# A change to a kernel

A Trainium2 kernel in Tile for eight cores. Each change is traced through the code before it is run; then its result is given, and at the end why.

## The inputs

From the reference program:

~~~python
kernel_name = 'mk_seq_preln_d2_jaxref_r8_156705'
~~~

The reference program's inputs, by name, type and shape, before any split over the cores:

~~~text
L0_attn_x: bfloat16 [2, 512, 512]
L0_attn_Wq: bfloat16 [512, 512]
L0_attn_Wk: bfloat16 [512, 128]
L0_attn_Wv: bfloat16 [512, 128]
L0_attn_Wo: bfloat16 [512, 512]
L0_ffn_w1q: bfloat16 [1376, 128]
L0_ffn_a1: bfloat16 [2, 512]
L0_ffn_b1: bfloat16 [1376, 2]
L0_ffn_w3q: bfloat16 [1376, 128]
L0_ffn_a3: bfloat16 [2, 512]
L0_ffn_b3: bfloat16 [1376, 2]
L0_ffn_w2q: bfloat16 [512, 344]
L0_ffn_a2: bfloat16 [2, 1376]
L0_ffn_b2: bfloat16 [512, 2]
L1_attn_wq: bfloat16 [512, 4096]
L1_attn_wk: bfloat16 [512, 1024]
L1_attn_wv: bfloat16 [512, 1024]
L1_attn_wo: bfloat16 [4096, 512]
L1_ffn_w_gate_up: bfloat16 [2752, 512]
L1_ffn_w_down: bfloat16 [512, 1376]
~~~

## The kernel

This version passes the check below.

~~~python
import numpy as np
import ml_dtypes
import concourse.bass as bass
from concourse import mybir
A = mybir.AluOpType
AF = mybir.ActivationFunctionType
BF = mybir.dt.bfloat16
F32 = mybir.dt.float32
NPBF = ml_dtypes.bfloat16
ALL8 = ("core_a", "core_b", "hbm")
GROUPS = [list(range(8))]
NEG = -1.0e30
EPS = 1e-5
KO = [0, 512, 896, 1152]
def input_shard_spec():
    return {
        "L0_attn_x": ("core_a", None, None),
        "L1_attn_wq": (None, ALL8),
        "L1_attn_wk": (None, ALL8),
        "L1_attn_wv": (None, ALL8),
        "L1_ffn_w_gate_up": (ALL8, None),
        "L1_ffn_w_down": (ALL8, None),
    }
def _tables():
    t = np.arange(512, dtype=np.float32)
    inv0 = (1.0 / 500000.0 ** (np.arange(0, 16, 2, dtype=np.float32) / 16)).astype(np.float32)
    f0 = t[:, None] * inv0[None, :]
    c0, s0 = np.cos(f0), np.sin(f0)
    rope0 = np.concatenate([c0, c0, s0, -s0], axis=1).astype(np.float32)
    HD = 128
    inv = 1.0 / 500000.0 ** (np.arange(0, HD, 2, dtype=np.float64) / HD)
    wl = 2.0 * np.pi / inv
    smooth = (1024 / wl - 1.0) / (4.0 - 1.0)
    sc = np.where(wl > 1024.0, inv / 8.0, inv)
    mid = (wl <= 1024.0) & (wl >= 256.0)
    sc = np.where(mid, (1 - smooth) * inv / 8.0 + smooth * inv, sc).astype(np.float32)
    f1 = sc[:, None] * t[None, :]
    cos1 = np.concatenate([np.cos(f1), np.cos(f1)], axis=0)
    sin1 = np.concatenate([np.sin(f1), -np.sin(f1)], axis=0)
    own = np.zeros((8, 128, 32), np.float32)
    msk = np.zeros((8, 128, 128), np.float32)
    for c in range(8):
        j = c % 4
        for i in range(4):
            for r in range(32):
                own[c, i * 32 + r] = rope0[i * 128 + 32 * j + r]
        for r in range(32):
            row = np.where(np.arange(128) > 32 * j + r, NEG, 0.0)
            for h in range(4):
                msk[c, h * 32 + r] = row
    mask1 = np.where(np.arange(128)[None, :] > np.arange(128)[:, None], NEG, 0.0)
    return dict(
        rope0=rope0,
        own=own.reshape(1024, 32),
        msk=msk.reshape(1024, 128).astype(NPBF),
        cs1=np.stack([cos1, sin1], axis=1).reshape(128, 1024).astype(NPBF),
        cst=np.concatenate([np.eye(128), np.kron(np.ones((4, 4)), np.eye(32)), mask1], axis=1).astype(NPBF),
    )
def kernel(tc, ins, outs):
    nc = tc.nc
    out = outs[0]
    T = _tables()
    d_rope0 = nc.inline_tensor(T["rope0"], name="rope0_tab")
    d_own = nc.inline_tensor(T["own"], name="own_tab")
    d_msk = nc.inline_tensor(T["msk"], name="msk_tab")
    d_cs1 = nc.inline_tensor(T["cs1"], name="cs1_tab")
    d_cst = nc.inline_tensor(T["cst"], name="cst_tab")
    x = ins["L0_attn_x"]
    from contextlib import ExitStack
    with ExitStack() as es:
        es.enter_context(nc.allow_low_precision(reason="bf16 operands, fp32 accumulation"))
        es.enter_context(nc.allow_non_contiguous_dma(reason="tiny lora factors"))
        P = es.enter_context(tc.sbuf_pool(name="persist", bufs=1))
        W = es.enter_context(tc.sbuf_pool(name="work", bufs=2))
        psA = es.enter_context(tc.psum_pool(name="psA", bufs=3))
        psB = es.enter_context(tc.psum_pool(name="psB", bufs=2))
        psC = es.enter_context(tc.psum_pool(name="psC", bufs=2))
        psP = es.enter_context(tc.psum_pool(name="psP", bufs=1))
        def pA():
            return psA.tile([128, 512], F32, name="pA")
        def pB():
            return psB.tile([128, 512], F32, name="pB")
        def pC():
            return psC.tile([128, 512], F32, name="pC")
        def pCb():
            return psC.tile([128, 1024], BF, name="pC")
        def pP():
            return psP.tile([128, 512], F32, name="pP")
        def pPb():
            return psP.tile([128, 1024], BF, name="pP")
        pid = nc.partition_id()
        offj = (pid % 4) * 32
        xb = P.tile([128, 4, 512], BF, name="xb", tag="e0")
        xo = P.tile([128, 512], BF, name="xo")
        cst = P.tile([128, 384], BF, name="cst")
        ident, A32, mask1 = cst[:, 0:128], cst[:, 128:256], cst[:, 256:384]
        for i in range(4):
            eng = nc.sync if i % 2 == 0 else nc.scalar
            eng.dma_start(out=xb[:, i, :], in_=x[0, i * 128 : (i + 1) * 128, :])
        nc.scalar.dma_start(out=cst[:], in_=d_cst[:])
        wkv = P.tile([128, 4, 256], BF, name="wkv")
        nc.sync.dma_start(out=wkv[:, :, 0:128], in_=ins["L0_attn_Wk"].rearrange("(c p) d -> p c d", p=128))
        nc.scalar.dma_start(out=wkv[:, :, 128:256], in_=ins["L0_attn_Wv"].rearrange("(c p) d -> p c d", p=128))
        rope0 = P.tile([128, 4, 32], F32, name="rope0")
        nc.sync.dma_start(out=rope0[:], in_=d_rope0.rearrange("(i p) f -> p i f", p=128))
        wq0 = P.tile([128, 4, 512], BF, name="wq0", tag="e2")
        nc.sync.dma_start(out=wq0[:], in_=ins["L0_attn_Wq"].rearrange("(c p) d -> p c d", p=128))
        ropeo = P.tile([128, 32], F32, name="ropeo")
        nc.gpsimd.dma_start(out=ropeo[:], in_=d_own[bass.ds(pid * 128, 128), :])
        mt0 = P.tile([128, 512], BF, name="mt0")
        maskB = mt0[:, 384:512]
        nc.gpsimd.dma_start(out=maskB, in_=d_msk[bass.ds(pid * 128, 128), :])
        wgu_s = P.tile([128, 3, 512], BF, name="wgu_s", tag="k3")
        wgu = ins["L1_ffn_w_gate_up"]
        nc.sync.dma_start(out=wgu_s[:, 0:2, :], in_=wgu[0:256, :].rearrange("(t p) d -> p t d", p=128))
        nc.sync.dma_start(out=wgu_s[0:88, 2, :], in_=wgu[256:344, :])
        wd_s = P.tile([64, 1376], BF, name="wd_s", tag="k4")
        nc.sync.dma_start(out=wd_s[:], in_=ins["L1_ffn_w_down"][:, :])
        w13 = P.tile([128, 2, 11, 128], BF, name="w13", tag="e5")
        for g, nm in enumerate(("L0_ffn_w1q", "L0_ffn_w3q")):
            nc.sync.dma_start(out=w13[:, g, 0:10, :], in_=ins[nm][0:1280, :].rearrange("(t p) d -> p t d", p=128))
            nc.sync.dma_start(out=w13[0:96, g, 10, :], in_=ins[nm][1280:1376, :])
        w2s = P.tile([128, 4, 344], BF, name="w2s")
        nc.sync.dma_start(out=w2s[:], in_=ins["L0_ffn_w2q"].rearrange("(t p) f -> p t f", p=128))
        wo0 = P.tile([128, 4, 512], BF, name="wo0", tag="e3")
        wo0v = ins["L0_attn_Wo"].rearrange("(k h d) n -> k h d n", k=8, h=4)
        for k in range(8):
            nc.sync.dma_start(out=wo0[16 * k : 16 * k + 16, :, :], in_=wo0v[k].rearrange("h d n -> d h n"))
        a13 = P.tile([4, 512], BF, name="a13")
        b13 = P.tile([4, 2, 1376], BF, name="b13", tag="e4")
        nc.gpsimd.memset(b13[:], 0.0)
        for g, (na, nb) in enumerate((("L0_ffn_a1", "L0_ffn_b1"), ("L0_ffn_a3", "L0_ffn_b3"))):
            nc.sync.dma_start(out=a13[2 * g : 2 * g + 2, :], in_=ins[na][:, :])
            nc.sync.dma_start(out=b13[2 * g : 2 * g + 2, g, :], in_=ins[nb].rearrange("f c -> c f"))
        a2s = P.tile([2, 1376], BF, name="a2s")
        b2t = P.tile([2, 512], BF, name="b2t")
        nc.sync.dma_start(out=a2s[:], in_=ins["L0_ffn_a2"][:, :])
        nc.sync.dma_start(out=b2t[:], in_=ins["L0_ffn_b2"].rearrange("f c -> c f"))
        wq1 = P.tile([128, 4, 512], BF, name="wq1")
        nc.sync.dma_start(out=wq1[:], in_=ins["L1_attn_wq"].rearrange("(c p) d -> p c d", p=128))
        wkv1 = P.tile([128, 4, 256], BF, name="wkv1")
        nc.sync.dma_start(out=wkv1[:, :, 0:128], in_=ins["L1_attn_wk"].rearrange("(c p) d -> p c d", p=128))
        nc.sync.dma_start(out=wkv1[:, :, 128:256], in_=ins["L1_attn_wv"].rearrange("(c p) d -> p c d", p=128))
        cs1 = P.tile([128, 2, 512], BF, name="cs1")
        nc.sync.dma_start(out=cs1[:], in_=d_cs1.rearrange("p (c t) -> p c t", c=2))
        wo1t = P.tile([128, 32, 512], BF, name="wo1t")
        wov = ins["L1_attn_wo"].rearrange("(h p) n -> p h n", p=128)
        def wo1(hd):
            return wo1t[:, hd, :]
        half = P.tile([128, 4], F32, name="half")
        nc.vector.memset(half[:], -0.5)
        Kp = P.tile([128, 4, 8, 32], BF, name="Kp", tag="k0")
        nc.vector.memset(Kp[:], 0.0)
        nc.vector.memset(Kp[:, :, :, 16:17], -1.0)
        Qp = P.tile([128, 2, 4, 4, 32], BF, name="Qp", tag="k1")
        nc.vector.memset(Qp[:], 0.0)
        mp = P.tile([128, 2, 4, 128], BF, name="mp", tag="k2")
        nc.gpsimd.memset(mp[:], 0.0)
        Va = P.tile([128, 4, 8, 17], BF, name="Va")
        nc.gpsimd.memset(Va[:, :, :, 16:17], 1.0)
        nc.gpsimd.memset(mt0[:, 0:384], 0.0)
        mt1 = P.tile([128, 512], BF, name="mt1")
        Va1 = P.tile([128, 2, 4, 128], BF, name="Va1")
        def layernorm(src, dst):
            st = W.tile([128, 6], F32, name="st", bufs=4)
            mv = W.tile([128, 2], F32, name="mv", bufs=4)
            rs = W.tile([128, 1], F32, name="rs", bufs=4)
            nc.vector.bn_stats(out=st[:], in_=src)
            nc.vector.bn_aggr(out=mv[:], in_=st[:])
            nc.vector.tensor_scalar(rs[:], mv[:, 1:2], EPS, None, op0=A.add)
            nc.gpsimd.tensor_tensor(rs[:], rs[:], half[:, 0:1], op=A.pow)
            nc.vector.tensor_scalar(dst, src, mv[:, 0:1], rs[:], op0=A.subtract, op1=A.mult)
        def transpose4(src, dst, eng):
            pt = pCb()
            for c in range(4):
                nc.tensor.transpose(pt[:, c * 128 : (c + 1) * 128], src[:, c * 128 : (c + 1) * 128], ident)
            pv = pt[:, 0:512].rearrange("p (c t) -> p c t", c=4)
            if eng == "v":
                nc.vector.tensor_copy(dst, pv)
            else:
                nc.scalar.copy(dst, pv)
        xT = P.tile([128, 4, 512], BF, name="xT", tag="e1")
        xoT = P.tile([128, 4, 128], BF, name="xoT")
        KT = [P.tile([128, 512], BF, name=f"KT{g}") for g in range(2)]
        QT = [P.tile([128, 4, 4, 32], BF, name=f"QT{g}") for g in range(2)]
        QTa = [P.tile([128, 4, 4, 32], BF, name=f"QTa{g}") for g in range(2)]
        mv0 = P.tile([128, 4, 2], F32, name="mv0")
        rs0 = P.tile([128, 4], F32, name="rs0")
        for i2 in range(2):
            for i in (2 * i2, 2 * i2 + 1):
                st = W.tile([128, 6], F32, name="st", bufs=4)
                nc.vector.bn_stats(out=st[:], in_=xb[:, i, :])
                nc.vector.bn_aggr(out=mv0[:, i, :], in_=st[:])
            i = 2 * i2
            nc.vector.tensor_scalar(rs0[:, i : i + 2], mv0[:, i : i + 2, 1], EPS, None, op0=A.add)
            nc.gpsimd.tensor_tensor(rs0[:, i : i + 2], rs0[:, i : i + 2], half[:, 0:2], op=A.pow)
        for i2 in range(2):
            kv = pA()
            for ii in range(2):
                i = 2 * i2 + ii
                xn = W.tile([128, 512], BF, name="xn", tag="xn", bufs=3)
                nc.vector.tensor_scalar(xn[:], xb[:, i, :], mv0[:, i, 0:1], rs0[:, i : i + 1], op0=A.subtract, op1=A.mult)
                transpose4(xn, xT[:, :, i * 128 : (i + 1) * 128], "s")
                for c in range(4):
                    nc.tensor.matmul(kv[:, ii * 256 : ii * 256 + 256], lhsT=xT[:, c, i * 128 : (i + 1) * 128], rhs=wkv[:, c, :], start=(c == 0), stop=(c == 3))
            kvv = kv[:].rearrange("p (i v k d) -> p i v k d", i=2, v=2, k=8)
            t1 = W.tile([128, 512], F32, name="rt1", tag="f32", bufs=4)
            t2 = W.tile([128, 512], F32, name="rt2", tag="f32", bufs=4)
            t1v = t1[:, 0:256].rearrange("p (i k d) -> p i k d", i=2, k=8)
            t2v = t2[:, 0:256].rearrange("p (i k d) -> p i k d", i=2, k=8)
            tab = rope0[:, 2 * i2 : 2 * i2 + 2, :]
            nc.vector.tensor_tensor(t1v, kvv[:, :, 0], tab[:, :, 0:16].unsqueeze(2).to_broadcast([128, 2, 8, 16]), op=A.mult)
            nc.vector.tensor_tensor(t2v, kvv[:, :, 0], tab[:, :, 16:32].unsqueeze(2).to_broadcast([128, 2, 8, 16]), op=A.mult)
            kd = Kp[:, 2 * i2 : 2 * i2 + 2]
            nc.vector.tensor_tensor(kd[..., 0:8], t1v[..., 0:8], t2v[..., 8:16], op=A.add)
            nc.vector.tensor_tensor(kd[..., 8:16], t1v[..., 8:16], t2v[..., 0:8], op=A.add)
            nc.scalar.copy(Va[:, 2 * i2 : 2 * i2 + 2, :, 0:16], kvv[:, :, 1])
        jv = nc.vector.snap((nc.vector.partition_id() % 4) * 32)
        for c in range(4):
            nc.vector.tensor_copy(
                xoT[:, c, :].rearrange("p (i r) -> p i r", i=4),
                xT[:, c, :].rearrange("p (i t) -> p i t", i=4)[:, :, bass.ds(jv, 32)],
            )
        qps = pA()
        for c in range(4):
            nc.tensor.matmul(qps[:], lhsT=xoT[:, c, :], rhs=wq0[:, c, :], start=(c == 0), stop=(c == 3))
        qv = qps[:].rearrange("p (n d) -> p n d", n=32)
        t1 = W.tile([128, 512], F32, name="rt1", tag="f32", bufs=4)
        t2 = W.tile([128, 512], F32, name="rt2", tag="f32", bufs=4)
        t1v = t1[:].rearrange("p (n d) -> p n d", n=32)
        t2v = t2[:].rearrange("p (n d) -> p n d", n=32)
        nc.vector.tensor_tensor(t1v, qv, ropeo[:, 0:16].unsqueeze(1).to_broadcast([128, 32, 16]), op=A.mult)
        nc.vector.tensor_tensor(t2v, qv, ropeo[:, 16:32].unsqueeze(1).to_broadcast([128, 32, 16]), op=A.mult)
        for g in range(2):
            qd = Qp[:, g].rearrange("p h s d -> p s h d")
            w1 = t1v[:, 16 * g : 16 * g + 16, :].rearrange("p (s h) d -> p s h d", h=4)
            w2 = t2v[:, 16 * g : 16 * g + 16, :].rearrange("p (s h) d -> p s h d", h=4)
            nc.vector.tensor_tensor(qd[..., 0:8], w1[..., 0:8], w2[..., 8:16], op=A.add)
            nc.vector.tensor_tensor(qd[..., 8:16], w1[..., 8:16], w2[..., 0:8], op=A.add)
        for i in range(4):
            nc.gpsimd.dma_start(out=xo[32 * i : 32 * i + 32, :], in_=x[0, bass.ds(offj + i * 128, 32), :])
        nc.gpsimd.memset(mt1[:, 0:384], 0.0)
        nc.gpsimd.tensor_copy(mt1[:, 384:512], mask1)
        for g in range(2):
            pt = pCb()
            for i in range(4):
                nc.tensor.transpose(pt[:, i * 128 : (i + 1) * 128], Kp[:, i, 4 * g : 4 * g + 4, :], ident)
            nc.scalar.copy(KT[g][:], pt[:, 0:512])
            pq = pCb()
            for h in range(4):
                nc.tensor.transpose(pq[:, h * 128 : (h + 1) * 128], Qp[:, g, h, :, :], ident)
            nc.vector.tensor_copy(
                QT[g][:].rearrange("p i h r -> p h i r"),
                pq[:, 0:512].rearrange("p (h i r) -> p h i r", h=4, i=4),
            )
        def gather(dst, src, pattern):
            with tc.collective(replica_groups=GROUPS, shared_outs=[dst], sems=1) as cc:
                (recv,) = cc.sems
                n = cc.remote_dma_broadcast_einops(dst, src, remote_sem=recv, repeat=pattern)
                cc.wait_inc(recv, n, acquire=[dst])
        cn = P.tile([128, 4, 8, 16], BF, name="cn")
        for g in range(2):
            for i in range(4):
                N = (i + 1) * 128
                for s in range(4):
                    sp = pA()
                    nc.tensor.matmul(sp[:, 0:N], lhsT=QT[g][32 * s : 32 * s + 32, i, :, :], rhs=KT[g][32 * s : 32 * s + 32, 0:N], start=True, stop=True)
                    scr = W.tile([128, 512], BF, name="scr")
                    nc.vector.tensor_tensor_reduce(
                        out=scr[:, 0:N], in0=sp[:, 0:N], in1=mt0[:, 512 - N : 512], scale=1.0, scalar=-3.0e38,
                        op0=A.add, op1=A.max, accum_out=mp[:, g, i, 32 * s + 16 : 32 * s + 17],
                    )
            pm = pCb()
            for i in range(4):
                nc.tensor.transpose(pm[:, i * 128 : (i + 1) * 128], mp[:, g, i, :], ident)
            nc.vector.tensor_tensor(
                QTa[g][:].rearrange("p i h r -> p (i h r)"), QT[g][:].rearrange("p i h r -> p (i h r)"), pm[:, 0:512], op=A.add
            )
        pre1 = P.tile([128, 4, 344], BF, name="pre1")
        for c2 in range(2):
            pw = pPb()
            for cc in range(2):
                c = c2 * 2 + cc
                for t, M in enumerate((128, 128, 88)):
                    o = cc * 344 + t * 128
                    nc.tensor.transpose(pw[:, o : o + M], wgu_s[0:M, t, c * 128 : (c + 1) * 128], ident[0:M, 0:M])
            nc.scalar.copy(pre1[:, 2 * c2 : 2 * c2 + 2, :], pw[:, 0:688].rearrange("p (c f) -> p c f", c=2))
        pre1d = P.tile([128, 11, 64], BF, name="pre1d")
        nc.gpsimd.memset(pre1d[:, 10, :], 0.0)
        pw = pPb()
        for it in range(11):
            M = min(128, 1376 - it * 128)
            nc.tensor.transpose(pw[0:M, it * 64 : it * 64 + 64], wd_s[:, it * 128 : it * 128 + M], ident[0:64, 0:64])
        nc.scalar.mul(pre1d[:, 0:10, :], pw[:, 0:640].rearrange("p (c f) -> p c f", f=64), 0.5)
        nc.scalar.mul(pre1d[0:96, 10, :], pw[0:96, 640:704], 0.5)
        Wgu1 = P.tile([128, 4, 2752], BF, name="Wgu1")
        Wd1 = P.tile([128, 11, 512], BF, name="Wd1")
        with tc.collective(replica_groups=GROUPS, shared_outs=[Wgu1[:], Wd1[:]], sems=2) as cc:
            r1, r2 = cc.sems
            n1 = cc.remote_dma_broadcast_einops(Wgu1[:], pre1[:], remote_sem=r1, repeat="R p c f -> S p c (R f)")
            n2 = cc.remote_dma_broadcast_einops(Wd1[:], pre1d[:], remote_sem=r2, repeat="R p c f -> S p c (R f)")
            cc.wait_inc(r1, n1, acquire=[Wgu1[:]])
            cc.wait_inc(r2, n2, acquire=[Wd1[:]])
        w1T = P.tile([128, 2, 1376], BF, name="w1T")
        for g in range(2):
            for lo, hi in ((0, 8), (8, 11)):
                pw = pPb()
                for it in range(lo, hi):
                    M = min(128, 1376 - it * 128)
                    nc.tensor.transpose(pw[:, (it - lo) * 128 : (it - lo) * 128 + M], w13[0:M, g, it, :], ident[0:M, 0:M])
                n = min(hi * 128, 1376) - lo * 128
                nc.scalar.copy(w1T[:, g, lo * 128 : lo * 128 + n], pw[:, 0:n])
        w2T = P.tile([128, 3, 512], BF, name="w2T")
        pw = pPb()
        for t in range(2):
            for k in range(4):
                nc.tensor.transpose(pw[:, t * 512 + k * 128 : t * 512 + k * 128 + 128], w2s[:, k, t * 128 : t * 128 + 128], ident)
        nc.scalar.mul(w2T[:, 0:2, :], pw[:].rearrange("p (t n) -> p t n", t=2), 0.5)
        pw = pPb()
        for k in range(4):
            nc.tensor.transpose(pw[0:88, k * 128 : k * 128 + 128], w2s[:, k, 256:344], ident)
        for c in range(4):
            nc.tensor.transpose(pw[:, 512 + 4 * c : 516 + 4 * c], a13[:, c * 128 : c * 128 + 128], ident[0:4, 0:4])
        for q in range(4):
            for t, M in enumerate((128, 128, 88)):
                o = 528 + (q * 3 + t) * 2
                nc.tensor.transpose(pw[0:M, o : o + 2], a2s[:, q * 344 + t * 128 : q * 344 + t * 128 + M], ident[0:2, 0:2])
        nc.scalar.mul(w2T[0:88, 2, :], pw[0:88, 0:512], 0.5)
        aT = P.tile([128, 4, 4], BF, name="aT")
        nc.vector.tensor_copy(aT[:], pw[:, 512:528].rearrange("p (c f) -> p c f", c=4))
        a2T = P.tile([128, 4, 3, 2], BF, name="a2T")
        a2v = pw[:, 528:552].rearrange("p (q t f) -> p q t f", q=4, t=3)
        nc.vector.tensor_copy(a2T[:, :, 0:2, :], a2v[:, :, 0:2, :])
        nc.vector.tensor_copy(a2T[0:88, :, 2, :], a2v[0:88, :, 2, :])
        nc.sync.dma_start(out=wo1t[:, 0:16, :], in_=wov[:, 0:16, :])
        nc.sync.dma_start(out=wo1t[:, 16:32, :], in_=wov[:, 16:32, :])
        for g in range(2):
            PTs = []
            for s in range(4):
                PT = W.tile([128, 1280], BF, name="PT0", tag="PT", bufs=4)
                PTs.append(PT)
            for kt in range(4):
                N = 512 - 128 * kt
                for s in range(4):
                    st = pB()
                    nc.tensor.matmul(st[:, 0:N], lhsT=KT[g][32 * s : 32 * s + 32, kt * 128 : (kt + 1) * 128],
                                     rhs=QTa[g][32 * s : 32 * s + 32, kt:4, :, :], start=True, stop=False)
                    nc.tensor.matmul(st[:, 0:128], lhsT=mt0[32 * s : 32 * s + 32, 384:512], rhs=A32[32 * s : 32 * s + 32, :], start=False, stop=True)
                    nc.scalar.activation(PTs[s][:, KO[kt] : KO[kt] + N], st[:, 0:N], AF.Exp, scale=0.25)
            cp = pC()
            for s in range(4):
                for i in range(4):
                    o = (s * 4 + i) * 17
                    for kt in range(i + 1):
                        nc.tensor.matmul(cp[:, o : o + 17], lhsT=PTs[s][:, KO[kt] + (i - kt) * 128 : KO[kt] + (i - kt + 1) * 128],
                                         rhs=Va[:, kt, 4 * g + s, :], start=(kt == 0), stop=(kt == i))
            cpv = cp[:, 0:272].rearrange("p (s i d) -> p s i d", s=4, i=4)
            rec = W.tile([128, 4, 4, 1], F32, name="rec0")
            nc.vector.reciprocal(rec[:], cpv[:, :, :, 16:17])
            for s in range(4):
                nc.vector.tensor_tensor(cn[:, :, 4 * g + s, :], cpv[:, s, :, 0:16], rec[:, s, :, :].to_broadcast([128, 4, 16]), op=A.mult)
        pt = pCb()
        for i in range(4):
            nc.tensor.transpose(pt[:, i * 128 : (i + 1) * 128], cn[:, i, :, :], ident)
        cT = P.tile([128, 4, 4, 32], BF, name="cT")
        nc.vector.tensor_copy(cT[:].rearrange("p h i r -> p i h r"), pt[:, 0:512].rearrange("p (i h r) -> p i h r", i=4, h=4))
        op = pC()
        for h in range(4):
            nc.tensor.matmul(op[:], lhsT=cT[:, h, :, :], rhs=wo0[:, h, :], start=(h == 0), stop=(h == 3))
        x1 = P.tile([128, 512], F32, name="x1")
        nc.vector.tensor_tensor(x1[:], op[:], xo[:], op=A.add)
        def ffn(xin, xout, Wg, Wu, Wd, tag):
            xn = W.tile([128, 512], BF, name="xn", tag="xn", bufs=3)
            layernorm(xin, xn[:])
            xnT = W.tile([128, 4, 128], BF, name="fxT")
            transpose4(xn, xnT[:], "v")
            hT = P.tile([128, 11, 128], BF, name="hT", tag="k4")
            for b0 in range(0, 11, 4):
                tiles = list(range(b0, min(b0 + 4, 11)))
                gp, up = pA(), pB()
                for it in tiles:
                    M = min(128, 1376 - it * 128)
                    o = (it - b0) * 128
                    for (ps, Wm) in ((gp, Wg), (up, Wu)):
                        for c in range(4):
                            nc.tensor.matmul(ps[0:M, o : o + 128], lhsT=Wm[:, c, it * 128 : it * 128 + M], rhs=xnT[:, c, :], start=(c == 0), stop=(c == 3))
                full = [it for it in tiles if it < 10]
                parts = [(128, 0, len(full) * 128, b0)]
                if 10 in tiles:
                    parts.append((96, len(full) * 128, len(full) * 128 + 128, 10))
                for (M, lo, hi, it0) in parts:
                    th = W.tile([128, 512], F32, name="th", tag="f32", bufs=4)
                    nc.scalar.activation(th[0:M, lo:hi], gp[0:M, lo:hi], AF.Tanh, scale=0.5)
                    tg = W.tile([128, 512], F32, name="tg", tag="f32", bufs=4)
                    nc.vector.scalar_tensor_tensor(tg[0:M, lo:hi], th[0:M, lo:hi], 1.0, gp[0:M, lo:hi], op0=A.add, op1=A.mult)
                    hv = hT[0:M, it0 : it0 + (hi - lo) // 128, :].rearrange("p a t -> p (a t)")
                    nc.vector.tensor_tensor(hv, tg[0:M, lo:hi], up[0:M, lo:hi], op=A.mult)
            yp = pC()
            for it in range(11):
                M = min(128, 1376 - it * 128)
                nc.tensor.matmul(yp[:], lhsT=hT[0:M, it, :], rhs=Wd[0:M, it, :], start=(it == 0), stop=(it == 10))
            nc.vector.tensor_tensor(xout, yp[:], xin, op=A.add)
        x2 = P.tile([128, 512], F32, name="x2", tag="k2")
        xn = W.tile([128, 512], BF, name="xn", tag="xn", bufs=3)
        layernorm(x1[:], xn[:])
        pt = pCb()
        for c in range(4):
            nc.tensor.transpose(pt[:, c * 128 : (c + 1) * 128], xn[:, c * 128 : (c + 1) * 128], ident)
        xnT = W.tile([128, 4, 128], BF, name="fxT")
        nc.vector.tensor_copy(xnT[:], pt[:, 0:512].rearrange("p (c t) -> p c t", c=4))
        px = pC()
        for c in range(4):
            nc.tensor.matmul(px[:, 0:128], lhsT=xn[:, c * 128 : (c + 1) * 128], rhs=ident, start=(c == 0), stop=(c == 3))
        xsT = P.tile([128, 128], BF, name="xsT")
        nc.scalar.copy(xsT[:], px[:, 0:128])
        pu = pC()
        for c in range(4):
            nc.tensor.matmul(pu[0:4, 0:128], lhsT=aT[:, c, :], rhs=xnT[:, c, :], start=(c == 0), stop=(c == 3))
        u4 = P.tile([4, 128], BF, name="u4")
        nc.scalar.mul(u4[:], pu[0:4, 0:128], 0.5)
        h0 = P.tile([128, 3, 4, 128], BF, name="h0", tag="k3")
        hs = P.tile([128, 3, 128], BF, name="hs")
        for t, M in enumerate((128, 128, 88)):
            gp, up = pA(), pB()
            for q in range(4):
                o = q * 344 + t * 128
                for g, ps in ((0, gp), (1, up)):
                    nc.tensor.matmul(ps[0:M, q * 128 : q * 128 + 128], lhsT=w1T[:, g, o : o + M], rhs=xsT[:], start=True, stop=False)
                    nc.tensor.matmul(ps[0:M, q * 128 : q * 128 + 128], lhsT=b13[:, g, o : o + M], rhs=u4[:], start=False, stop=True)
            th = W.tile([128, 512], F32, name="th", tag="f32", bufs=4)
            nc.scalar.activation(th[0:M, :], gp[0:M, :], AF.Tanh, scale=0.5)
            tg = W.tile([128, 512], F32, name="tg", tag="f32", bufs=4)
            nc.vector.scalar_tensor_tensor(tg[0:M, :], th[0:M, :], 1.0, gp[0:M, :], op0=A.add, op1=A.mult)
            nc.vector.tensor_tensor(h0[0:M, t].rearrange("p q n -> p (q n)"), tg[0:M, :], up[0:M, :], op=A.mult)
            ht = W.tile([128, 2, 128], BF, name="ht")
            nc.vector.tensor_tensor(ht[0:M], h0[0:M, t, 0:2, :], h0[0:M, t, 2:4, :], op=A.add)
            nc.vector.tensor_tensor(hs[0:M, t, :], ht[0:M, 0, :], ht[0:M, 1, :], op=A.add)
        pu = pC()
        for t, M in enumerate((128, 128, 88)):
            for q in range(4):
                nc.tensor.matmul(pu[0:2, 0:128], lhsT=a2T[0:M, q, t, :], rhs=h0[0:M, t, q, :], start=(t == 0 and q == 0), stop=(t == 2 and q == 3))
        u2 = P.tile([2, 128], BF, name="u2")
        nc.scalar.mul(u2[:], pu[0:2, 0:128], 0.25)
        yp = pC()
        for t, M in enumerate((128, 128, 88)):
            nc.tensor.matmul(yp[:], lhsT=hs[0:M, t, :], rhs=w2T[0:M, t, :], start=(t == 0), stop=False)
        nc.tensor.matmul(yp[:], lhsT=u2[:], rhs=b2t[:], start=False, stop=True)
        nc.vector.tensor_tensor(x2[:], yp[:], x1[:], op=A.add)
        xn = W.tile([128, 512], BF, name="xn", tag="xn", bufs=3)
        layernorm(x2[:], xn[:])
        xs = P.tile([128, 4, 128], BF, name="xs")
        transpose4(xn, xs[:], "v")
        xg = P.tile([128, 16, 8, 32], BF, name="xg", tag="xgfin")
        xsv = xs[:].rearrange("p c (i r) -> p (c i) r", r=32)
        with tc.collective(replica_groups=GROUPS, shared_outs=[xg[:]], sems=1) as cc:
            n = cc.remote_dma_broadcast_einops(xg[:, 0:8], xsv[:, 0:8], remote_sem=cc.sems[0], repeat="R p f r -> S p f R r")
            n += cc.remote_dma_broadcast_einops(xg[:, 8:16], xsv[:, 8:16], remote_sem=cc.sems[0], repeat="R p f r -> S p f R r")
            cc.wait_inc(cc.sems[0], n, acquire=[xg[:]])
        KT1 = P.tile([128, 2, 512], BF, name="KT1", tag="k0")
        QT1t = [P.tile([128, 2, 2, 512], BF, name=f"QT1_{q}", tag=f"e{1 + q}") for q in range(2)]
        QT1 = [QT1t[h // 2][:, h % 2] for h in range(4)]
        def xview(b, c):
            return xg[:, 4 * c : 4 * c + 4, 4 * b : 4 * b + 4, :]
        def proj_rope(wsl, b, dst):
            ps = pA()
            for c in range(4):
                nc.tensor.matmul(ps[:], lhsT=wsl(c), rhs=xview(b, c), start=(c == 0), stop=(c == 3))
            qb = W.tile([128, 512], BF, name="qb", bufs=3)
            nc.scalar.copy(qb[:], ps[:])
            t1 = W.tile([128, 512], BF, name="qt1", bufs=3)
            t2 = W.tile([128, 512], BF, name="qt2", bufs=3)
            nc.gpsimd.tensor_tensor(t1[:], qb[:], cs1[:, 0, :], op=A.mult)
            nc.vector.tensor_tensor(t2[0:64, :], qb[64:128, :], cs1[64:128, 1, :], op=A.mult)
            nc.vector.tensor_tensor(t2[64:128, :], qb[0:64, :], cs1[0:64, 1, :], op=A.mult)
            nc.vector.tensor_tensor(dst, t1[:], t2[:], op=A.add)
        sendt = [P.tile([128, 2, 8, 128], BF, name="send01", tag="e0"), P.tile([128, 2, 8, 128], BF, name="send23", tag="e4")]
        recvt = [P.tile([128, 2, 8, 128], BF, name="recv01", tag="e3"), P.tile([128, 2, 8, 128], BF, name="recv23", tag="e5")]
        send = [sendt[h // 2][:, h % 2] for h in range(4)]
        recv = [recvt[h // 2][:, h % 2] for h in range(4)]
        SC1 = float(1.0 / np.sqrt(128.0))
        for b in range(2):
            proj_rope(lambda c: wkv1[:, c, 0:128], b, KT1[:, b, :])
            vp = pB()
            for i in range(4):
                for c in range(4):
                    nc.tensor.matmul(vp[:, i * 128 : (i + 1) * 128], lhsT=xg[:, 4 * c + i, 4 * b : 4 * b + 4, :].rearrange("p R r -> p (R r)"), rhs=wkv1[:, c, 128:256], start=(c == 0), stop=(c == 3))
            nc.scalar.copy(Va1[:, b], vp[:].rearrange("p (i d) -> p i d", i=4))
        for h in range(4):
            for b in range(2):
                proj_rope(lambda c: wq1[:, c, h * 128 : (h + 1) * 128], b, QT1[h][:, b, :])
        wop = pP()
        def wo_part(h):
            for c in range(8):
                nc.tensor.matmul(wop[:], lhsT=recv[h][:, c, :], rhs=wo1(4 * c + h), start=(h == 0 and c == 0), stop=(h == 3 and c == 7))
        with tc.collective(replica_groups=GROUPS, shared_outs=recv, sems=4) as cc:
            for h in range(4):
                for b in range(2):
                    nm = W.tile([128, 4], F32, name="nm", bufs=3)
                    ls = W.tile([128, 4], F32, name="ls", bufs=3)
                    PT = W.tile([128, 4, 512], BF, name="PT1", tag="PT", bufs=4)
                    for qt in range(4):
                        N = (qt + 1) * 128
                        sp = pA()
                        nc.tensor.matmul(sp[:, 0:N], lhsT=QT1[h][:, b, qt * 128 : (qt + 1) * 128], rhs=KT1[:, b, 0:N], start=True, stop=True)
                        sm = W.tile([128, 512], F32, name="sm", tag="f32", bufs=4)
                        nc.vector.tensor_tensor_reduce(
                            out=sm[:, 0:N], in0=sp[:, 0:N], in1=mt1[:, 512 - N : 512], scale=-SC1, scalar=3.0e38,
                            op0=A.add, op1=A.min, accum_out=nm[:, qt : qt + 1],
                        )
                        pe = W.tile([128, 512], BF, name="pe", tag="xn", bufs=3)
                        nc.scalar.activation(pe[:, 0:N], sm[:, 0:N], AF.Exp, scale=-1.0, bias=nm[:, qt : qt + 1], accum_out=ls[:, qt : qt + 1])
                        nc.vector.reciprocal(ls[:, qt : qt + 1], ls[:, qt : qt + 1])
                        dg = W.tile([128, 128], BF, name="dg", bufs=3)
                        nc.gpsimd.tensor_scalar(dg[:], ident, ls[:, qt : qt + 1], None, op0=A.mult)
                        pt = pB()
                        for kt in range(qt + 1):
                            nc.tensor.matmul(pt[:, kt * 128 : kt * 128 + 128], lhsT=pe[:, kt * 128 : kt * 128 + 128], rhs=dg[:], start=True, stop=True)
                        dst = PT[:, 0 : qt + 1, qt * 128 : qt * 128 + 128]
                        src = pt[:, 0:N].rearrange("p (k q) -> p k q", q=128)
                        if qt < 3:
                            nc.vector.tensor_copy(dst, src)
                        else:
                            nc.scalar.copy(dst, src)
                    cp = pC()
                    for kt in range(4):
                        nc.tensor.matmul(cp[:, kt * 128 : 512], lhsT=Va1[:, b, kt, :], rhs=PT[:, kt, kt * 128 : 512], start=(kt == 0), stop=(kt == 3))
                    nc.scalar.copy(
                        send[h][:, 4 * b : 4 * b + 4, :].rearrange("p j (i r) -> p i j r", i=4),
                        cp[:].rearrange("p (i j r) -> p i j r", i=4, j=4),
                    )
                n = cc.remote_dma_broadcast_einops(recv[h], send[h], remote_sem=cc.sems[h], rearrange="R p S f -> S p R f")
                cc.wait_inc(cc.sems[h], n, acquire=[recv[h]])
                if h > 0:
                    wo_part(h - 1)
        wo_part(3)
        op = wop
        x3 = P.tile([128, 512], F32, name="x3", tag="k1")
        nc.vector.tensor_tensor(x3[:], op[:], x2[:], op=A.add)
        xf = P.tile([128, 512], BF, name="xf")
        ffn(x3[:], xf[:], Wgu1[:, :, 0:1376], Wgu1[:, :, 1376:2752], Wd1, "f1")
        fin = P.tile([128, 8, 512], BF, name="fin", tag="xgfin")
        gather(fin[:], xf[:], "R p f -> S p R f")
        outv = out[:, :, :].rearrange("b (i j r) d -> i r b j d", i=4, j=4)
        for i in range(4):
            for b in range(2):
                nc.sync.dma_start(out=outv[i, :, b], in_=fin[32 * i : 32 * i + 32, 4 * b : 4 * b + 4, :])
~~~

## The check

Each version is built for the chip and then run in the instruction-level simulator with its race detector on. The run must end, and the outputs must be finite and agree with the reference within bounds. A version can fail by a data race, a semaphore race, a deadlock, NaN or inf, wrong values, a read of memory that it has not written, or a refusal by the build. The simulator fills memory that was never written with NaN and refuses most reads of bytes that still belong to an earlier tile. Tile gives a tile its slot at its first write; tiles of one tag take their slots in the order in which the code first writes them, while other ready work may be reordered; a deadlock over slots is found when the kernel is built. The race detector takes semaphore waits and drains, with what follows from them, as order. Queue order serves between TensorE's matmuls and transposes, except in the row-tile case below; on another engine it does not order a compute instruction's write after an earlier compute instruction's read, whatever the distance. It also counts as data races, when nothing orders them, two engines on one PSUM bank and 32-partition quadrant, reads included; two matmuls from different row tiles of one tiling mode into one bank and quadrant; and two Pool instructions in which different Q7 cores both read or both write the same 16 partitions, the cores being counted from each operand's start partition. A wait on an engine's compute instruction covers its earlier compute instructions. Most reads of SBUF or PSUM bytes last written under another tensor's name are refused, padding included.

## Change 1, to the kernel above

~~~diff
--- before.py
+++ after.py
@@ -89,7 +89,6 @@
         def pPb():
             return psP.tile([128, 1024], BF, name="pP")
         pid = nc.partition_id()
-        offj = (pid % 4) * 32
         xb = P.tile([128, 4, 512], BF, name="xb", tag="e0")
         xo = P.tile([128, 512], BF, name="xo")
         cst = P.tile([128, 384], BF, name="cst")
@@ -122,20 +121,21 @@
             nc.sync.dma_start(out=w13[0:96, g, 10, :], in_=ins[nm][1280:1376, :])
         w2s = P.tile([128, 4, 344], BF, name="w2s")
         nc.sync.dma_start(out=w2s[:], in_=ins["L0_ffn_w2q"].rearrange("(t p) f -> p t f", p=128))
+        offs = nc.sync.snap((nc.sync.partition_id() % 4) * 32)
+        for i in range(4):
+            nc.sync.dma_start(out=xo[32 * i : 32 * i + 32, :], in_=x[0, bass.ds(offs + i * 128, 32), :])
         wo0 = P.tile([128, 4, 512], BF, name="wo0", tag="e3")
         wo0v = ins["L0_attn_Wo"].rearrange("(k h d) n -> k h d n", k=8, h=4)
         for k in range(8):
             nc.sync.dma_start(out=wo0[16 * k : 16 * k + 16, :, :], in_=wo0v[k].rearrange("h d n -> d h n"))
         a13 = P.tile([4, 512], BF, name="a13")
-        b13 = P.tile([4, 2, 1376], BF, name="b13", tag="e4")
-        nc.gpsimd.memset(b13[:], 0.0)
         for g, (na, nb) in enumerate((("L0_ffn_a1", "L0_ffn_b1"), ("L0_ffn_a3", "L0_ffn_b3"))):
             nc.sync.dma_start(out=a13[2 * g : 2 * g + 2, :], in_=ins[na][:, :])
-            nc.sync.dma_start(out=b13[2 * g : 2 * g + 2, g, :], in_=ins[nb].rearrange("f c -> c f"))
         a2s = P.tile([2, 1376], BF, name="a2s")
-        b2t = P.tile([2, 512], BF, name="b2t")
+        b2t = P.tile([128, 512], BF, name="b2t")
+        nc.vector.memset(b2t[:], 0.0)
         nc.sync.dma_start(out=a2s[:], in_=ins["L0_ffn_a2"][:, :])
-        nc.sync.dma_start(out=b2t[:], in_=ins["L0_ffn_b2"].rearrange("f c -> c f"))
+        nc.sync.dma_start(out=b2t[0:2, :], in_=ins["L0_ffn_b2"].rearrange("f c -> c f"))
         wq1 = P.tile([128, 4, 512], BF, name="wq1")
         nc.sync.dma_start(out=wq1[:], in_=ins["L1_attn_wq"].rearrange("(c p) d -> p c d", p=128))
         wkv1 = P.tile([128, 4, 256], BF, name="wkv1")
@@ -179,6 +179,13 @@
                 nc.vector.tensor_copy(dst, pv)
             else:
                 nc.scalar.copy(dst, pv)
+        def warm(n, lhsT, rhs):
+            wf = psP.tile([128, 512], F32, name="pP")
+            for _ in range(n):
+                nc.tensor.matmul(wf[:], lhsT=lhsT, rhs=rhs, start=True, stop=True)
+        zt = P.tile([128, 512], BF, name="zt", tag="k4")
+        nc.vector.memset(zt[:], 0.0)
+        warm(18, zt[:, 0:128], zt[:])
         xT = P.tile([128, 4, 512], BF, name="xT", tag="e1")
         xoT = P.tile([128, 4, 128], BF, name="xoT")
         KT = [P.tile([128, 512], BF, name=f"KT{g}") for g in range(2)]
@@ -198,7 +205,7 @@
             kv = pA()
             for ii in range(2):
                 i = 2 * i2 + ii
-                xn = W.tile([128, 512], BF, name="xn", tag="xn", bufs=3)
+                xn = W.tile([128, 512], BF, name="xn", tag="xn", bufs=5)
                 nc.vector.tensor_scalar(xn[:], xb[:, i, :], mv0[:, i, 0:1], rs0[:, i : i + 1], op0=A.subtract, op1=A.mult)
                 transpose4(xn, xT[:, :, i * 128 : (i + 1) * 128], "s")
                 for c in range(4):
@@ -212,8 +219,8 @@
             nc.vector.tensor_tensor(t1v, kvv[:, :, 0], tab[:, :, 0:16].unsqueeze(2).to_broadcast([128, 2, 8, 16]), op=A.mult)
             nc.vector.tensor_tensor(t2v, kvv[:, :, 0], tab[:, :, 16:32].unsqueeze(2).to_broadcast([128, 2, 8, 16]), op=A.mult)
             kd = Kp[:, 2 * i2 : 2 * i2 + 2]
-            nc.vector.tensor_tensor(kd[..., 0:8], t1v[..., 0:8], t2v[..., 8:16], op=A.add)
-            nc.vector.tensor_tensor(kd[..., 8:16], t1v[..., 8:16], t2v[..., 0:8], op=A.add)
+            nc.gpsimd.tensor_tensor(kd[..., 0:8], t1v[..., 0:8], t2v[..., 8:16], op=A.add)
+            nc.gpsimd.tensor_tensor(kd[..., 8:16], t1v[..., 8:16], t2v[..., 0:8], op=A.add)
             nc.scalar.copy(Va[:, 2 * i2 : 2 * i2 + 2, :, 0:16], kvv[:, :, 1])
         jv = nc.vector.snap((nc.vector.partition_id() % 4) * 32)
         for c in range(4):
@@ -237,8 +244,14 @@
             w2 = t2v[:, 16 * g : 16 * g + 16, :].rearrange("p (s h) d -> p s h d", h=4)
             nc.vector.tensor_tensor(qd[..., 0:8], w1[..., 0:8], w2[..., 8:16], op=A.add)
             nc.vector.tensor_tensor(qd[..., 8:16], w1[..., 8:16], w2[..., 0:8], op=A.add)
-        for i in range(4):
-            nc.gpsimd.dma_start(out=xo[32 * i : 32 * i + 32, :], in_=x[0, bass.ds(offj + i * 128, 32), :])
+        b13 = P.tile([128, 2, 1376], BF, name="b13", tag="e0")
+        nc.gpsimd.memset(b13[:], 0.0)
+        for g, nb in enumerate(("L0_ffn_b1", "L0_ffn_b3")):
+            nc.gpsimd.dma_start(out=b13[2 * g : 2 * g + 2, g, :], in_=ins[nb].rearrange("f c -> c f"))
+        u4 = P.tile([128, 128], BF, name="u4")
+        u2 = P.tile([128, 128], BF, name="u2")
+        nc.gpsimd.memset(u4[:], 0.0)
+        nc.gpsimd.memset(u2[:], 0.0)
         nc.gpsimd.memset(mt1[:, 0:384], 0.0)
         nc.gpsimd.tensor_copy(mt1[:, 384:512], mask1)
         for g in range(2):
@@ -342,7 +355,7 @@
             for kt in range(4):
                 N = 512 - 128 * kt
                 for s in range(4):
-                    st = pB()
+                    st = pA() if g == 1 and s % 2 == 0 else pB()
                     nc.tensor.matmul(st[:, 0:N], lhsT=KT[g][32 * s : 32 * s + 32, kt * 128 : (kt + 1) * 128],
                                      rhs=QTa[g][32 * s : 32 * s + 32, kt:4, :, :], start=True, stop=False)
                     nc.tensor.matmul(st[:, 0:128], lhsT=mt0[32 * s : 32 * s + 32, 384:512], rhs=A32[32 * s : 32 * s + 32, :], start=False, stop=True)
@@ -367,10 +380,11 @@
         op = pC()
         for h in range(4):
             nc.tensor.matmul(op[:], lhsT=cT[:, h, :, :], rhs=wo0[:, h, :], start=(h == 0), stop=(h == 3))
+        warm(7, wo0[:, 0, 0:128], cT[:])
         x1 = P.tile([128, 512], F32, name="x1")
         nc.vector.tensor_tensor(x1[:], op[:], xo[:], op=A.add)
         def ffn(xin, xout, Wg, Wu, Wd, tag):
-            xn = W.tile([128, 512], BF, name="xn", tag="xn", bufs=3)
+            xn = W.tile([128, 512], BF, name="xn", tag="xn", bufs=5)
             layernorm(xin, xn[:])
             xnT = W.tile([128, 4, 128], BF, name="fxT")
             transpose4(xn, xnT[:], "v")
@@ -401,7 +415,7 @@
                 nc.tensor.matmul(yp[:], lhsT=hT[0:M, it, :], rhs=Wd[0:M, it, :], start=(it == 0), stop=(it == 10))
             nc.vector.tensor_tensor(xout, yp[:], xin, op=A.add)
         x2 = P.tile([128, 512], F32, name="x2", tag="k2")
-        xn = W.tile([128, 512], BF, name="xn", tag="xn", bufs=3)
+        xn = W.tile([128, 512], BF, name="xn", tag="xn", bufs=5)
         layernorm(x1[:], xn[:])
         pt = pCb()
         for c in range(4):
@@ -416,8 +430,7 @@
         pu = pC()
         for c in range(4):
             nc.tensor.matmul(pu[0:4, 0:128], lhsT=aT[:, c, :], rhs=xnT[:, c, :], start=(c == 0), stop=(c == 3))
-        u4 = P.tile([4, 128], BF, name="u4")
-        nc.scalar.mul(u4[:], pu[0:4, 0:128], 0.5)
+        nc.scalar.mul(u4[0:4, :], pu[0:4, 0:128], 0.5)
         h0 = P.tile([128, 3, 4, 128], BF, name="h0", tag="k3")
         hs = P.tile([128, 3, 128], BF, name="hs")
         for t, M in enumerate((128, 128, 88)):
@@ -439,14 +452,13 @@
         for t, M in enumerate((128, 128, 88)):
             for q in range(4):
                 nc.tensor.matmul(pu[0:2, 0:128], lhsT=a2T[0:M, q, t, :], rhs=h0[0:M, t, q, :], start=(t == 0 and q == 0), stop=(t == 2 and q == 3))
-        u2 = P.tile([2, 128], BF, name="u2")
-        nc.scalar.mul(u2[:], pu[0:2, 0:128], 0.25)
+        nc.scalar.mul(u2[0:2, :], pu[0:2, 0:128], 0.25)
         yp = pC()
         for t, M in enumerate((128, 128, 88)):
             nc.tensor.matmul(yp[:], lhsT=hs[0:M, t, :], rhs=w2T[0:M, t, :], start=(t == 0), stop=False)
         nc.tensor.matmul(yp[:], lhsT=u2[:], rhs=b2t[:], start=False, stop=True)
         nc.vector.tensor_tensor(x2[:], yp[:], x1[:], op=A.add)
-        xn = W.tile([128, 512], BF, name="xn", tag="xn", bufs=3)
+        xn = W.tile([128, 512], BF, name="xn", tag="xn", bufs=5)
         layernorm(x2[:], xn[:])
         xs = P.tile([128, 4, 128], BF, name="xs")
         transpose4(xn, xs[:], "v")
@@ -465,7 +477,7 @@
             ps = pA()
             for c in range(4):
                 nc.tensor.matmul(ps[:], lhsT=wsl(c), rhs=xview(b, c), start=(c == 0), stop=(c == 3))
-            qb = W.tile([128, 512], BF, name="qb", bufs=3)
+            qb = W.tile([128, 512], BF, name="qb", tag="qb", bufs=3)
             nc.scalar.copy(qb[:], ps[:])
             t1 = W.tile([128, 512], BF, name="qt1", bufs=3)
             t2 = W.tile([128, 512], BF, name="qt2", bufs=3)
@@ -485,14 +497,14 @@
                 for c in range(4):
                     nc.tensor.matmul(vp[:, i * 128 : (i + 1) * 128], lhsT=xg[:, 4 * c + i, 4 * b : 4 * b + 4, :].rearrange("p R r -> p (R r)"), rhs=wkv1[:, c, 128:256], start=(c == 0), stop=(c == 3))
             nc.scalar.copy(Va1[:, b], vp[:].rearrange("p (i d) -> p i d", i=4))
-        for h in range(4):
-            for b in range(2):
-                proj_rope(lambda c: wq1[:, c, h * 128 : (h + 1) * 128], b, QT1[h][:, b, :])
         wop = pP()
         def wo_part(h):
             for c in range(8):
                 nc.tensor.matmul(wop[:], lhsT=recv[h][:, c, :], rhs=wo1(4 * c + h), start=(h == 0 and c == 0), stop=(h == 3 and c == 7))
         with tc.collective(replica_groups=GROUPS, shared_outs=recv, sems=4) as cc:
+            for h in range(4):
+                for b in range(2):
+                    proj_rope(lambda c: wq1[:, c, h * 128 : (h + 1) * 128], b, QT1[h][:, b, :])
             for h in range(4):
                 for b in range(2):
                     nm = W.tile([128, 4], F32, name="nm", bufs=3)
@@ -507,26 +519,32 @@
                             out=sm[:, 0:N], in0=sp[:, 0:N], in1=mt1[:, 512 - N : 512], scale=-SC1, scalar=3.0e38,
                             op0=A.add, op1=A.min, accum_out=nm[:, qt : qt + 1],
                         )
-                        pe = W.tile([128, 512], BF, name="pe", tag="xn", bufs=3)
+                        pe = W.tile([128, 512], BF, name="pe", tag="xn", bufs=5)
                         nc.scalar.activation(pe[:, 0:N], sm[:, 0:N], AF.Exp, scale=-1.0, bias=nm[:, qt : qt + 1], accum_out=ls[:, qt : qt + 1])
-                        nc.vector.reciprocal(ls[:, qt : qt + 1], ls[:, qt : qt + 1])
-                        dg = W.tile([128, 128], BF, name="dg", bufs=3)
-                        nc.gpsimd.tensor_scalar(dg[:], ident, ls[:, qt : qt + 1], None, op0=A.mult)
-                        pt = pB()
+                        pt = psB.tile([128, 1024], BF, name="pB")
                         for kt in range(qt + 1):
-                            nc.tensor.matmul(pt[:, kt * 128 : kt * 128 + 128], lhsT=pe[:, kt * 128 : kt * 128 + 128], rhs=dg[:], start=True, stop=True)
+                            nc.tensor.transpose(pt[:, kt * 128 : kt * 128 + 128], pe[:, kt * 128 : kt * 128 + 128], ident)
                         dst = PT[:, 0 : qt + 1, qt * 128 : qt * 128 + 128]
                         src = pt[:, 0:N].rearrange("p (k q) -> p k q", q=128)
-                        if qt < 3:
+                        if qt < 2:
                             nc.vector.tensor_copy(dst, src)
                         else:
                             nc.scalar.copy(dst, src)
+                    rc = W.tile([128, 4], BF, name="rc")
+                    nc.vector.reciprocal(rc[:], ls[:])
+                    rb = pCb()
+                    for qt in range(4):
+                        nc.tensor.transpose(rb[:, qt * 128 : qt * 128 + 128], rc[:, qt : qt + 1].to_broadcast([128, 128]), ident)
+                    rbs = W.tile([128, 512], BF, name="rbs", tag="qb", bufs=3)
+                    nc.vector.tensor_copy(rbs[:], rb[:, 0:512])
                     cp = pC()
                     for kt in range(4):
                         nc.tensor.matmul(cp[:, kt * 128 : 512], lhsT=Va1[:, b, kt, :], rhs=PT[:, kt, kt * 128 : 512], start=(kt == 0), stop=(kt == 3))
-                    nc.scalar.copy(
+                    nc.vector.tensor_tensor(
                         send[h][:, 4 * b : 4 * b + 4, :].rearrange("p j (i r) -> p i j r", i=4),
                         cp[:].rearrange("p (i j r) -> p i j r", i=4, j=4),
+                        rbs[:].rearrange("p (i j r) -> p i j r", i=4, j=4),
+                        op=A.mult,
                     )
                 n = cc.remote_dma_broadcast_einops(recv[h], send[h], remote_sem=cc.sems[h], rearrange="R p S f -> S p R f")
                 cc.wait_inc(cc.sems[h], n, acquire=[recv[h]])
~~~

### Trace

1. Hunks in order.
 - `offj` is removed. The `xo` loads move from the Pool queue to SP, with `offs`.
 - `b13` leaves tag e4. It becomes 128 partitions high under tag e0, is zeroed on Pool and is loaded from Pool.
 - `b2t` becomes [128, 512], with a Vector memset before its DMA.
 - `warm` allocates `wf` from psP under the name pP. `zt` is new, in P with tag k4. `warm(18, ...)` follows.
 - Tag xn goes from 3 to 5 buffers.
 - The two `kd` adds move to Pool.
 - `u4` and `u2` become 128 high and are zeroed early.
 - `st` alternates between pA and pB for g == 1.
 - `warm(7, ...)` follows the `wo0` projection.
 - qb gains an explicit tag.
 - The `proj_rope` loops over q move inside the collective.
 - `dg` is removed. Transposes into a bf16 pB tile, `rc`, `rb`, `rbs` and a multiply into `send` replace it.

2. `xo` on SP. Four loads write `xo[32 * i : 32 * i + 32, :]` from rows `offs + i * 128`. For j = 3 the last starts at 96 + 384 = 480 and ends at 512, the row count of x. The only reader is the add into `x1`, a tracked dependency. The rows are those the old loads read.

3. `b13` under e0. Tag e0 is now first written in the order `xb`, `b13`, `send01`. Can `b13`'s memset get the slot? It needs `xb` released. `xb`'s last reader is the fourth `tensor_scalar` into `xn`, which needs only LayerNorm work and an xn slot. The memset of all 128 rows precedes the two DMAs into rows 0-1 and 2-3, the same bytes in tracked order. `send01` needs `b13`'s FFN matmuls done, and these come before `xg`. Taken alone, this tag makes no cycle.

4. Widened contractions. `lhsT=b13[:, g, o : o + M], rhs=u4[:]` now contracts 128 rows. Rows 4-127 of both are zero from memsets, and `u4[0:4, :]` is written by the scalar mul. In `b13`, g = 0 has rows 0-1 and g = 1 rows 2-3; the others are zero. `u2` and `b2t` likewise hold data in rows 0-1 only. Every byte is written and the products are unchanged.

5. `zt`. The lines are `zt = P.tile([128, 512], BF, name="zt", tag="k4")` and `nc.vector.memset(zt[:], 0.0)`. Pool P has `bufs=1`, so k4 has one slot. Who holds it?
 - `wd_s = P.tile([64, 1376], BF, name="wd_s", tag="k4")`, written earlier in the code by `nc.sync.dma_start(out=wd_s[:], ...)`.
 - First writes on k4 therefore go `wd_s`, `zt`, `hT`.
 - `zt`'s memset must wait until every access of `wd_s` is done. The accesses after the load are the 11 transposes `nc.tensor.transpose(pw[0:M, it * 64 : it * 64 + 64], wd_s[:, ...], ident[0:64, 0:64])`.
 - Those stand much later in the code, after the layer-0 score loop.

 The wait alone would only make the warm-up late, since other ready work may run first. It is harmless only if those transposes do not need the warm-up.

6. Do they? Their output is `pw = pPb()`, which is `psP.tile([128, 1024], BF, name="pP")`. The warm-up's output is `wf = psP.tile([128, 512], F32, name="pP")`. psP has `bufs=1`, so all pP tiles share one slot. Could `wf` have a tag of its own, from its variable? The pools take 3 + 2 + 2 + 1 = 8 banks, all that PSUM has according to the Trainium skill's PSUM page. A separate tag would need a ninth. The file names tiles as `pC` in both `pC()` and `pCb()` so that they share, and `wf` follows that pattern.

7. pP first writes by hand, in code order:
 - 1st: `wf` of `warm(18, zt[:, 0:128], zt[:])`.
 - 2nd: `pw` for `pre1`, c2 = 0.
 - 3rd: `pw` for `pre1`, c2 = 1.
 - 4th: `pw` for `pre1d`, reading `wd_s`.
 - Then the `w1T` and `w2T` tiles, `wf` of `warm(7)`, and `wop`.

 Within a tag the order of first writes is the code's, so the 4th cannot be written before the 1st has been written and released.

8. Closing the circle.
 - The first warm matmul, which gives `wf` its slot, reads `zt` and so waits for `zt`'s memset.
 - The memset waits for the k4 slot, meaning the release of `wd_s`.
 - That release waits for the 11 transposes into the 4th pP tile.
 - That tile waits for the first `wf` to be written and released.

 Does any line break it? `wd_s` has no other copy, and no earlier instruction reads it out. `zt` has no other tag, and both tags have one buffer. Reordering ready work does not help, because none of these four is ready. This is a cycle over slots, independent of timing.

9. Pool `kd` adds. t1, t2 and Kp are in SBUF, so no PSUM operand reaches Pool. Inputs and output all start at partition 0, so each Q7 core serves its own 16 partitions. The two adds write disjoint columns.

10. `st` from pA for g == 1. For s = 0..3 each tile is its own bank, and the two matmuls into it share row tile 32*s, so the accumulation keeps one row tile per bank. The exp reads it after the second matmul. pA rotates over three banks.

11. The softmax rewrite. For qt = 3 four bf16 transposes fill 512 columns, 1024 bytes of a 2 KiB bank. `rc` holds reciprocals of all four `ls` columns. Transposing a step-0 broadcast of `rc[:, qt]` gives rb[d, q] = rc[q] on every row, the per-query factor. `cp` is [d, query], so multiplying by `rbs` normalises correctly. The multiply has one PSUM tensor, `cp`, and one SBUF tensor, `rbs`. `PT` entries above the causal blocks are not read: kt uses columns from kt * 128.

12. `warm(7, wo0[:, 0, 0:128], cT[:])` reads written tiles, with 4 * 4 * 32 = 512 columns, one bank. Its `wf` has no reader, so it is released after its last matmul. Nothing it waits for sits behind it.

13. Space. xn adds two 1024-byte buffers and `dg` gives back 768. e0 grows by 1408 and e4 shrinks by 1408. The growth is small.

14. Weighing. The cycle k4 -> pP -> k4 through `zt`, `wd_s` and `wf` holds on every schedule and is met during slot allocation, before anything runs. The other hunks show no fault. The forecast is that the build reports a deadlock over slots.

Verdict before the run: it deadlocks (chance of passing: 4 in 100).

### Result

The version deadlocked.

~~~text
concourse.bass_interp.DeadlockException: Deadlock detected!
Tile zt_195 (needed by I-196, InstMemset from kernel.py::187) is waiting for a slot of tag 'k4' of pool 'persist' (bufs=1); all of that tag's slots are held by wd_s_141.
If the tiles on a line above must be live at the same time, raise bufs= for their tag or give some of them another tag.
Core 0, ins I-198, InstMatmult from kernel.py::185 deadlocked waiting for instruction I-196, InstMemset from kernel.py::187 to complete in instruction I-198
Core 0, ins I-199, InstMatmult from kernel.py::185 deadlocked waiting for instruction I-196, InstMemset from kernel.py::187 to complete in instruction I-199
Core 0, ins I-199, InstMatmult from kernel.py::185 deadlocked waiting for instruction I-198, InstMatmult from kernel.py::185 to start in instruction I-199
Core 0, ins I-200, InstMatmult from kernel.py::185 deadlocked waiting for instruction I-199, InstMatmult from kernel.py::185 to start in instruction I-200
Core 0, ins I-203, InstMatmult from kernel.py::185 deadlocked waiting for instruction I-196, InstMemset from kernels/t
~~~

## Trying a fix

Step 8 found this cycle. The message has `zt_195`, needed by I-196, waiting for tag k4's one slot, held by `wd_s_141`; matmuls I-198 onward wait behind that memset. The printed text is cut after that. A repair can give `zt` a slot free at the start.

~~~diff
--- before.py
+++ after.py
@@ -184,5 +184,5 @@
             for _ in range(n):
                 nc.tensor.matmul(wf[:], lhsT=lhsT, rhs=rhs, start=True, stop=True)
-        zt = P.tile([128, 512], BF, name="zt", tag="k4")
+        zt = P.tile([128, 512], BF, name="zt", tag="k5")
         nc.vector.memset(zt[:], 0.0)
         warm(18, zt[:, 0:128], zt[:])
@@ -382,5 +382,5 @@
             nc.tensor.matmul(op[:], lhsT=cT[:, h, :, :], rhs=wo0[:, h, :], start=(h == 0), stop=(h == 3))
         warm(7, wo0[:, 0, 0:128], cT[:])
-        x1 = P.tile([128, 512], F32, name="x1")
+        x1 = P.tile([128, 512], F32, name="x1", tag="k5")
         nc.vector.tensor_tensor(x1[:], op[:], xo[:], op=A.add)
         def ffn(xin, xout, Wg, Wu, Wd, tag):
~~~

`zt` becomes the first tile of its slot, so its memset waits for no release, the 18 matmuls run and `wf` frees pP for the weight transposes. `x1` is written much later and only waits for those matmuls. `x1` already had 2048 bytes per partition, so the space total stays the same. The remaining risk is a fault that the deadlock hid, in the rewritten softmax or the moved projections; the trace found none there. Chance of passing: 85 in 100.

The patched version was refused by the build.

~~~text
ValueError: This dma_start needs 1377 read and 1377 write descriptors per DMA engine (2 in use): one per contiguous run of the last dimension, plus one for the semaphore. On the nc.gpsimd queue each engine's descriptor ring holds 1023 (dynamic_dma_scratch_size / 16 - 1). Split it into several dma_starts, or make the runs longer. It runs on the largest number of engines, up to 16, that divides the size of the outermost dimension of size > 1 in both out and in_ (their shapes follow, out first): a multiple of 16 in both uses them all. Too many descriptors (out, then in_) for APs b13_325 and L0_ffn_b1 with shapes [2, 1376, 1] and [2, 1376, 1]; aps [[2752, 2], [1, 1376], [1, 1]] and [[1, 2], [2, 1376], [1, 1]]
Generated at kernel.py:250
ant_traceback:   File "test.py", line 546, in test_kernel
_ret = kernel(tc, ins, outs)
[cut]
~~~

### A second try, on top of the first

The slot cycle is no longer reported; a fault that the deadlock hid now shows. The traceback is cut, but the error is whole. Change 1 moved the loads of `L0_ffn_b1` and `L0_ffn_b3` into `b13` from `nc.sync` to `nc.gpsimd`. The source is walked as "f c -> c f", step 2 per element, so each of the 1376 elements of a row is a descriptor of its own. The outermost size 2 allows two engines: one row each, 1376 + 1 = 1377 against a Pool ring of 1023. Both loads break it. The repair must put them on a queue that holds 1377. SP allows 65,535 per engine by the Trainium skill's page on DMA, and it carried these same shapes in the passing kernel. The other Pool loads, `ropeo` and `maskB`, have contiguous rows.

~~~diff
--- before.py
+++ after.py
@@ -248,5 +248,5 @@
         nc.gpsimd.memset(b13[:], 0.0)
         for g, nb in enumerate(("L0_ffn_b1", "L0_ffn_b3")):
-            nc.gpsimd.dma_start(out=b13[2 * g : 2 * g + 2, g, :], in_=ins[nb].rearrange("f c -> c f"))
+            nc.sync.dma_start(out=b13[2 * g : 2 * g + 2, g, :], in_=ins[nb].rearrange("f c -> c f"))
         u4 = P.tile([128, 128], BF, name="u4")
         u2 = P.tile([128, 128], BF, name="u2")
~~~

On SP 1377 descriptors per engine are far below the limit, and the `b13` loads keep their shapes, slot and place after the Pool memset. They wait for that memset, which waits only for the last reader of `xb`, so no cycle arises on SP. No byte of space is added. What remains is a fault further on that the build had not reached, most likely in the transposed broadcast of `rc` or in the space total. Chance of passing: 82 in 100.

The patched version passed the check.

The pass confirms both cures together: the shared slot of `zt` and `x1`, and the `b13` loads on SP; it was not run on a chip. The patch cures both faults and adds no needless order. It gives up the Pool queue for the two `b13` loads, while their new tag, height and memset stay. The second try said that the repair must put the loads on a queue that holds 1377; that is too strict, since the message also offers to split each load into several `dma_start` calls. The first forecast looked for a hidden fault in the softmax or the projections; it lay in those loads.

## Why change 1 failed

The rule that decides the first fault is the check's: tiles of one tag are first written in code order, and a tag's slot is free only after its holder's last use. Before the change `wd_s` was the only early tile in k4, with `hT` behind it, and the first pP tile was a `pw` that did not wait for k4, so neither tag had a wait that led back to itself. The pP leg comes from the code and this rule; the printed part of the message shows only the k4 leg.

The second fault has a rule of its own, given by the build's refusal: a DMA issued from `nc.gpsimd` may need at most 1023 read and 1023 write descriptors per engine here, with one descriptor for each contiguous run of the last dimension and one for the semaphore. Before the change the `b13` loads went out on `nc.sync`, where that ring does not apply. The two faults are independent.

On a chip. The build stops while the instructions are being ordered, so no program exists and nothing reaches a chip.

The trace in hindsight. The forecast of a deadlock was right for the version as run. Step 8 decided it, joining the k4 wait of step 5 to the pP order of step 7; these hold. Step 14's clearance, "The other hunks show no fault", did not hold: once the cycle was gone, the build refused the Pool loads of `b13`. Step 3 had looked at their slot and byte order, not at their descriptors.

Recounted: the PSUM banks come to 3 + 2 + 2 + 1 = 8; `pre1d` is the fourth pP tile; `wd_s` has 11 transposes; e0 grows from 4096 to 5504 bytes, 1408 more; the last `xo` load ends at row 512. Step 6 inferred from the bank count and the naming pattern that `name="pP"` is the shared tag; no printed line states it, and the deadlock agrees. The clearances in steps 2, 4 and 9 to 12 had no run in the failing version. The patched version keeps those lines and passed with them, as it did with the rest of step 3.

To carry over. When an added early tile borrows a tag whose slots are all held, check whether a use that the holder must finish first needs a slot, such as a shared PSUM tile, that the added tile's own reader must take first. When a DMA moves to another queue, count its descriptors per engine against that queue's limit.
